# A change to a kernel

A Trainium2 kernel in Tile for eight cores. Each change is traced through the code before it is run; then its result is given, and at the end why.

## The inputs

From the reference program:

~~~python
kernel_name = 'mk_seq_preln_d1_jaxref_r8_59a183'
~~~

The reference program's inputs, by name, type and shape, before any split over the cores:

~~~text
L0_attn_x: bfloat16 [8, 512, 128]
L0_attn_qkv_w: bfloat16 [128, 16, 192]
L0_attn_qkv_b: bfloat16 [16, 192]
L0_attn_out_w: bfloat16 [16, 64, 128]
L0_attn_out_b: bfloat16 [128]
L0_ffn_Wqkv: bfloat16 [6, 128, 3072]
L0_ffn_q_scale: bfloat16 [6, 64]
L0_ffn_k_scale: bfloat16 [6, 64]
L0_ffn_Wo: bfloat16 [6, 1024, 128]
L0_ffn_ln_g: bfloat16 [6, 128]
L0_ffn_ln_b: bfloat16 [6, 128]
L0_ffn_W1: bfloat16 [6, 128, 682]
L0_ffn_b1: bfloat16 [6, 682]
L0_ffn_W2: bfloat16 [6, 341, 128]
L0_ffn_b2: bfloat16 [6, 128]
~~~

## The kernel

This version passes the check below.

~~~python
import numpy as np
import ml_dtypes
from concourse import mybir
import concourse.bass as bass
A = mybir.AluOpType
F = mybir.ActivationFunctionType
BF = mybir.dt.bfloat16
F32 = mybir.dt.float32
NEG = -1.0e30
DEPTH = 6
R_LO, R_HI = 1.0e-25, 1.0e25
EXPSET = "natural_log_exp_and_others"
def input_shard_spec():
    return {"L0_attn_x": (("core_a", "core_b", "hbm"), None, None)}
def _consts():
    half = np.arange(0, 64, 2, dtype=np.float64)
    inv_freq = 1.0 / 10000.0 ** (half / 64)
    base = (half + 0.4 * 64) / (1.4 * 64)
    def rot(pos, expo):
        m = np.zeros((64, 64))
        c, s = np.cos(pos * inv_freq), np.sin(pos * inv_freq)
        sc = base**expo
        i = np.arange(32)
        m[i, i] = c * sc
        m[i + 32, i] = -s * sc
        m[i + 32, i + 32] = c * sc
        m[i, i + 32] = s * sc
        return m
    rq = np.stack([rot(p, p / 16.0) for p in range(64)], 1)
    rk = np.stack([rot(p, -p / 16.0) for p in range(64)], 1)
    one = np.concatenate([rk, rq], 1)
    rope = np.zeros((128, 128, 128))
    rope[0:64, :, 0:64] = one
    rope[64:128, :, 64:128] = one
    rope = rope.reshape(128, -1)
    r64 = np.kron(np.eye(2), rot(-64, 4.0))
    ident = np.eye(128)
    p = np.arange(128)
    pk = p % 32
    c = np.arange(32)
    own = np.where(c[None] >= pk[:, None], 0.0, NEG)
    nxt = np.where(c[None] <= pk[:, None], 0.0, NEG)
    m64 = np.tile(np.where((p % 64 < 32)[:, None], nxt, own), (1, 2))
    m64z = m64.copy()
    m64z[0:32, 0:32] = NEG
    mask0 = np.where(p[None] >= p[:, None], 0.0, NEG)
    sel = np.zeros((128, 8, 32))
    selt = np.zeros((128, 8, 128))
    gm = (p[:, None] // 32 == np.arange(4)[None]) * 1.0
    for i in range(8):
        for hh in range(2):
            h = 2 * i + hh
            sel[64 * hh : 64 * hh + 64, i, h] = 1.0
            for g in range(4):
                selt[32 * g + h, i, 64 * hh : 64 * hh + 64] = 1.0
    ones = np.full((128, 128), 1.0 / 128)
    parts = dict(
        ident=ident, mask0=mask0, ones=ones, cent=np.eye(128) - ones, r64=r64, m64=m64, m64z=m64z, gm=gm,
        sel=sel.reshape(128, -1), selt=selt.reshape(128, -1),
    )
    offs, cols, o = {}, [], 0
    for k, v in parts.items():
        offs[k] = (o, v.shape[1])
        o += v.shape[1]
        cols.append(v)
    b16 = ml_dtypes.bfloat16
    return np.concatenate(cols, 1).astype(b16), offs, rope.astype(b16), np.eye(128, dtype=np.float32)
def kernel(tc, ins, outs):
    nc = tc.nc
    mm = nc.tensor.matmul
    act = nc.scalar.activation
    V = nc.vector
    cst_np, offs, rope_np, idf_np = _consts()
    cst_d = nc.inline_tensor(cst_np, name="cst_tab")
    rope_d = nc.inline_tensor(rope_np, name="rope_tab")
    idf_d = nc.inline_tensor(idf_np, name="idf_tab")
    import contextlib
    with contextlib.ExitStack() as es:
        wp = es.enter_context(tc.sbuf_pool(name="wp", bufs=1))
        sm = es.enter_context(tc.sbuf_pool(name="sm", bufs=2))
        ps = es.enter_context(tc.psum_pool(name="ps", bufs=4))
        def pst(shape, H, dt=F32):
            return ps.tile(shape, dt, name=f"p{H}", tag=f"p{H}")
        def bank(H):
            return pst([128, 512], H)
        sb = es.enter_context(tc.sbuf_pool(name="sb", bufs=2))
        x_tok = wp.tile([128, 4, 128], BF, name="x_tok")
        nc.sync.dma_start(out=x_tok[:], in_=ins["L0_attn_x"].rearrange("o (b p) e -> p (o b) e", p=128))
        cst = wp.tile([128, cst_np.shape[1]], BF, name="cst")
        def C(k):
            o, n = offs[k]
            return cst[:, o : o + n]
        ident = C("ident")
        def load_w0(w0, c):
            nc.sync.dma_start(out=w0[:, 1024 * c : 1024 * c + 1024].rearrange("p (h d) -> p h d", d=64),
                              in_=ins["L0_attn_qkv_w"][:, :, 64 * c : 64 * c + 64])
        def load_wo0(wo0):
            nc.sync.dma_start(
                out=wo0[:], in_=ins["L0_attn_out_w"].rearrange("(b t) d e -> (t d) b e", t=2)
            )
        w0 = sb.tile([128, 3072], BF, name="wqkv")
        b0r_ = sb.tile([128, 8, 256], BF, name="sq0_0", bufs=1)
        b0r = b0r_[0:8, 0:2].rearrange("p b t -> p (b t)")[:, 0:384].rearrange("p (c b d) -> p c b d", b=2, d=64)
        load_w0(w0, 0)
        for c in range(3):
            nc.sync.dma_start(
                out=b0r[:, c],
                in_=ins["L0_attn_qkv_b"].rearrange("(b t) (c d) -> b c t d", t=2, c=3)[:, c],
            )
        nc.sync.dma_start(out=cst[:, 0:512], in_=cst_d[:, 0:512])
        load_w0(w0, 1)
        load_w0(w0, 2)
        nc.sync.dma_start(out=cst[:, 512:], in_=cst_d[:, 512:])
        wo0 = sb.tile([128, 8, 128], BF, name="wo")
        load_wo0(wo0)
        ob_row = wp.tile([1, 128], BF, name="ob_row")
        nc.sync.dma_start(out=ob_row[:], in_=ins["L0_attn_out_b"].rearrange("(o e) -> o e", o=1))
        rows_ = sb.tile([128, 8, 256], BF, name="qk0_0", bufs=1)
        rows = rows_[0:6].rearrange("p b t -> p (b t)")
        o = 0
        for nm, n in (("L0_ffn_b1", 682), ("L0_ffn_ln_g", 128), ("L0_ffn_ln_b", 128), ("L0_ffn_b2", 128)):
            nc.sync.dma_start(out=rows[:, o : o + n], in_=ins[nm][:, :])
            o += n
        for nm in ("L0_ffn_q_scale", "L0_ffn_k_scale"):
            for _ in range(2):
                nc.sync.dma_start(out=rows[:, o : o + 64], in_=ins[nm][:, :])
                o += 64
        idf = wp.tile([128, 128], F32, name="idf")
        nc.sync.dma_start(out=idf[:], in_=idf_d[:, :])
        ropes = wp.tile([128, 128, 128], BF, name="ropes")
        nc.sync.dma_start(out=ropes[:].rearrange("p a b -> p (a b)"), in_=rope_d[:, :])
        tset = nc.scalar.preload_act_table_set(EXPSET)
        epsc = wp.tile([128, 1], F32, name="epsc")
        V.memset(epsc[:], 1e-5)
        ones1 = wp.tile([1, 128], BF, name="ones1")
        V.memset(ones1[:], 1.0)
        rall = wp.tile([128, 7, 4, 16], F32, name="rall")
        x1 = wp.tile([128, 4, 128], F32, name="x1")
        xfin = wp.tile([128, 512], F32, name="xfin")
        kx = wp.tile([128, 8, 8, 96], BF, name="kx")
        nc.gpsimd.memset(kx[:, :, 0, 0:32], 0.0)
        va = [wp.tile([128, 16, 66], BF, name=f"va{i}") for i in range(4)]
        vs = [wp.tile([128, 16, 66], BF, name=f"vs{i}") for i in range(4)]
        for t in va + vs:
            nc.gpsimd.memset(t[:, :, 64:66], 1.0)
        nc.gpsimd.memset(vs[0][0:32], 0.0)
        def shift_bufs(nm):
            t = wp.tile([128, 514], BF, name=nm)
            nc.gpsimd.memset(t[64:128, 1:2], 0.0)
            return t
        xsa = [shift_bufs(f"xsa{i}") for i in range(2)]
        xsb = [shift_bufs(f"xsb{i}") for i in range(2)]
        pcols = pst([128, 16, 8], 0, BF)
        segs = [(0, 128), (128, 128), (256, 85), (341, 128), (469, 128), (597, 85),
                (682, 128), (810, 128), (938, 128), (1066, 128), (1194, 128)]
        cols = wp.tile([128, 11, 6], F32, name="cols")
        V.memset(cols[:], 0.0)
        for i, (o, n) in enumerate(segs):
            nc.tensor.transpose(pcols[0:n, i, 0:6], rows[0:6, o : o + n], ident[0:6, 0:6])
        for i, (o, n) in enumerate(segs):
            if n == 85:
                V.tensor_copy(cols[0:n, i, :], pcols[0:n, i, 0:6])
        for lo, hi in ((0, 2), (3, 5), (6, 11)):
            V.tensor_copy(cols[:, lo:hi, :], pcols[:, lo:hi, 0:6])
        pcol0 = pst([128, 3, 8], 1, BF)
        for c in range(3):
            nc.tensor.transpose(pcol0[:, c, :], b0r[:, c].rearrange("b t d -> b (t d)"), ident[0:8, 0:8])
        b0 = wp.tile([128, 3, 8], F32, name="b0")
        V.tensor_copy(b0[:], pcol0[:])
        b0v = wp.tile([128, 8], BF, name="b0v")
        V.tensor_copy(b0v[:], pcol0[:, 2, :])
        pob = bank(1)
        for b in range(8):
            mm(pob[0:1, 0:128], lhsT=b0v[:, b : b + 1], rhs=wo0[:, b, :], start=(b == 0), stop=(b == 7))
        obr = wp.tile([1, 128], BF, name="obr")
        V.tensor_tensor(out=obr[:], in0=pob[0:1, 0:128], in1=ob_row[:], op=A.add)
        def ln_tok(src, dst, nb):
            st = sm.tile([128, 4, 6], F32, name="ln_st")
            mv = sm.tile([128, 4, 2], F32, name="ln_mv")
            for b in range(nb):
                V.bn_stats(out=st[:, b, :], in_=src[:, b, :])
            for b in range(nb):
                V.bn_aggr(out=mv[:, b, :], in_=st[:, b, :])
            rs = sm.tile([128, 4], F32, name="ln_rs")
            act(rs[:, 0:nb], mv[:, 0:nb, 1], F.Ln, bias=epsc[:])
            act(rs[:, 0:nb], rs[:, 0:nb], F.Exp, scale=-0.5)
            for b in range(nb):
                V.tensor_scalar(out=dst[:, b, :], in0=src[:, b, :], scalar1=mv[:, b, 0:1], scalar2=rs[:, b : b + 1],
                                op0=A.subtract, op1=A.mult)
        def nosync(later, earlier):
            tc.add_manual_dep(later.ins, earlier.ins.name,
                              mybir.DependencyInfo(mybir.DependencyClass.NoSync, mybir.DependencyReason.SCHED_ONLY),
                              reason="row tiles of one PSUM bank")
        last_gelu = [None]
        def exp_tables():
            w = nc.scalar.preload_act_table_set(EXPSET)
            if last_gelu[0] is not None:
                nosync(w, last_gelu[0])
            return w
        def norm_av(pav, nh, h0, otile, rslot):
            V.reciprocal(rslot[:, h0 : h0 + nh], pav[:, 0:nh, 64])
            V.tensor_tensor(
                out=otile[:, h0 : h0 + nh, :], in0=pav[:, 0:nh, 0:64],
                in1=rslot[:, h0 : h0 + nh].unsqueeze(2).to_broadcast([128, nh, 64]), op=A.mult)
        HG = ((0, 6), (6, 5), (11, 5))
        def to_ot(otile, ot, off, H):
            pt = pst([128, 8, 128], H, BF)
            of = otile[:].rearrange("p h d -> p (h d)")
            for b in range(8):
                nc.tensor.transpose(pt[:, b, :], of[:, 128 * b : 128 * b + 128], ident)
            V.tensor_copy(ot[:, :, off : off + 128], pt[:])
        def l0_qkv(b, H, T, w0, xnT, qk0, v0):
            xh = xnT[:, 256 * H : 256 * H + 256]
            pp = pst([128, 2, 256], T(b))
            for c in range(2):
                mm(pp[:, c], lhsT=w0[:, 1024 * c + 128 * b : 1024 * c + 128 * b + 128], rhs=xh, start=True, stop=True)
            for c in range(2):
                dst = qk0[2 * c + b // 4][:, b % 4, 256 * H : 256 * H + 256]
                if c == 0 or H == 1:
                    V.tensor_scalar(out=dst, in0=pp[:, c], scalar1=b0[:, c, b : b + 1], scalar2=None, op0=A.add)
                else:
                    act(dst, pp[:, c], F.Identity, bias=b0[:, c, b : b + 1])
            if b % 4 == 0:
                for tb in range(2 * H, 2 * H + 2):
                    hv = b // 4
                    pp = bank(T(tb))
                    mm(pp[:], lhsT=xnT[:, 128 * tb : 128 * tb + 128], rhs=w0[:, 2048 + 512 * hv : 2560 + 512 * hv],
                       start=True, stop=True)
                    V.tensor_copy(v0[tb][:, 8 * hv : 8 * hv + 8, 0:64], pp[:].rearrange("p (h d) -> p h d", d=64))
        def l0_half(H, st, safe):
            w0, wo0, xnT, qk0, v0 = st
            T = (lambda i: i % 2) if H == 0 else (lambda i: 1)
            banks = [[(0, 0, 2), (1, 1, 1)]] if H == 0 else [[(0, 2, 2), (1, 2, 2)], [(2, 2, 2), (3, 3, 1)]]
            seg, off = {}, 0
            for bk in banks:
                for kb, q0, nq in bk:
                    seg[kb] = (off, q0)
                    off += 128 * nq
            ncol = off
            o0 = [sb.tile([128, 16, 64], BF, name=f"ob_{1 - H}", bufs=2) for _ in range(2)]
            for b in range(8):
                l0_qkv(b, H, T, w0, xnT, qk0, v0)
                qT, kT = qk0[b // 4][:, b % 4], qk0[2 + b // 4][:, b % 4]
                p0 = sb.tile([128, 2, 896], BF, name="p0", bufs=3)
                sc = []
                for bk in banks:
                    pps = [bank(T(0)), bank(T(1))]
                    for n_, (kb, q0, nq) in enumerate(bk):
                        o = seg[kb][0] - seg[bk[0][0]][0]
                        for hh in range(2):
                            r = 64 * hh
                            mm(pps[hh][:, o : o + 128 * nq], lhsT=kT[r : r + 64, 128 * kb : 128 * kb + 128],
                               rhs=qT[r : r + 64, 128 * q0 : 128 * q0 + 128 * nq], start=(n_ == 0), stop=False,
                               tile_position=(r, 0), skip_group_check=True)
                    for hh in range(2):
                        for kb, q0, nq in bk:
                            if kb == q0:
                                o = seg[kb][0] - seg[bk[0][0]][0]
                                mm(pps[hh][:, o : o + 128], lhsT=ident, rhs=C("mask0"), start=False, stop=True,
                                   skip_group_check=True)
                    sc.append((pps, seg[bk[0][0]][0], sum(128 * x[2] for x in bk)))
                if safe:
                    for hh in range(2):
                        ss = sm.tile([128, 896], BF, name="sf_s", bufs=1)
                        for pps, o, n in sc:
                            V.tensor_copy(ss[:, o : o + n], pps[hh][:, 0:n])
                        for qb in range(2 * H, 2 * H + 2):
                            pt = pst([128, 4, 128], 0, BF)
                            for kb in range(qb + 1):
                                o = seg[kb][0] + 128 * (qb - seg[kb][1])
                                nc.tensor.transpose(pt[:, kb, :], ss[:, o : o + 128], ident)
                            m = sm.tile([128, 8], F32, name="sf_m", bufs=1)
                            V.reduce_max(m[:, 0:1], pt[:, 0 : qb + 1].rearrange("p a b -> p (a b)"), axis=mybir.AxisListType.X)
                            nb = sm.tile([128, 512], BF, name="sf_n", bufs=1)
                            V.tensor_scalar(out=nb[:, 0:128], in0=m[:, 0:1].to_broadcast([128, 128]), scalar1=-1.0,
                                            scalar2=None, op0=A.mult)
                            for kb in range(qb + 1):
                                o = seg[kb][0] + 128 * (qb - seg[kb][1])
                                pps, ob_, n = [x for x in sc if x[1] <= o < x[1] + x[2]][0]
                                mm(pps[hh][:, o - ob_ : o - ob_ + 128], lhsT=nb[:, 0:128], rhs=ident, start=False, stop=True,
                                   skip_group_check=True)
                for pps, o, n in sc:
                    for hh in range(2):
                        act(p0[:, hh, o : o + n], pps[hh][:, 0:n], F.Exp, scale=0.125)
                yield 1.0
                pav = pst([128, 2, 2, 65], T(b))
                for i in range(2):
                    qb = 2 * H + i
                    for hh in range(2):
                        for kb in range(qb + 1):
                            o = seg[kb][0] + 128 * (qb - seg[kb][1])
                            mm(pav[:, i, hh, :], lhsT=p0[:, hh, o : o + 128], rhs=v0[kb][:, 2 * b + hh, 0:65],
                               start=(i + hh + kb == 0), stop=(kb == qb), skip_group_check=True)
                for i in range(2):
                    rs = rall[:, 6, 2 * H + i, 2 * b : 2 * b + 2]
                    V.reciprocal(rs, pav[:, i, :, 64])
                    V.tensor_tensor(out=o0[i][:, 2 * b : 2 * b + 2, :], in0=pav[:, i, :, 0:64],
                                    in1=rs.unsqueeze(2).to_broadcast([128, 2, 64]), op=A.mult)
                yield 1.0
            ot0 = sb.tile([128, 8, 256], BF, name="qa_1", bufs=1)
            for i in range(2):
                to_ot(o0[i], ot0, 128 * i, T(i))
            yield 1.0
            py = bank(1)
            for i in range(2):
                for b in range(8):
                    mm(py[:, 128 * i : 128 * i + 128], lhsT=ot0[:, b, 128 * i : 128 * i + 128], rhs=wo0[:, b, :],
                       start=(b == 0), stop=False, skip_group_check=True)
                mm(py[:, 128 * i : 128 * i + 128], lhsT=ones1[:], rhs=obr[:], start=False, stop=True,
                   skip_group_check=True)
            xh = x1[:, 2 * H : 2 * H + 2]
            V.tensor_tensor(out=xh.rearrange("p a b -> p (a b)"), in0=py[:, 0:256],
                            in1=x_tok[:, 2 * H : 2 * H + 2].rearrange("p a b -> p (a b)"), op=A.add)
            xn2 = sm.tile([128, 2, 128], BF, name="xn2", bufs=1)
            ln_tok(xh, xn2, 2)
            yield 1.0
            ptx = pst([128, 2, 128], 1, BF)
            for i in range(2):
                nc.tensor.transpose(ptx[:, i, :], xn2[:, i, :], ident)
            pf = ptx[:].rearrange("p a b -> p (a b)")
            t0 = 256 * H
            V.tensor_copy(xsa[0][64:128, 2 + t0 : 258 + t0], pf[64:128])
            act(xsa[0][0:64, 1 + t0 : 257 + t0], pf[0:64], F.Copy)
            V.tensor_copy(XR[-1][:, t0 : t0 + 256], pf)
        LW, HS, XR, X2, tsets = {}, {}, {}, {}, {}
        def setup(l):
            wq = sb.tile([128, 3072], BF, name="wqkv")
            nc.sync.dma_start(out=wq[:], in_=ins["L0_ffn_Wqkv"][l])
            wo_l = sb.tile([128, 8, 128], BF, name="wo")
            nc.sync.dma_start(out=wo_l[:], in_=ins["L0_ffn_Wo"][l].rearrange("(b p) e -> p b e", p=128))
            w1_l = sb.tile([128, 682], BF, name="w1")
            nc.sync.dma_start(out=w1_l[:], in_=ins["L0_ffn_W1"][l])
            w2_l = sb.tile([128, 3, 128], BF, name="w2")
            nc.sync.dma_start(out=w2_l[:, 0:2, :], in_=ins["L0_ffn_W2"][l][0:256].rearrange("(b p) e -> p b e", p=128))
            nc.sync.dma_start(out=w2_l[0:85, 2, :], in_=ins["L0_ffn_W2"][l][256:341])
            lnb = sb.tile([128, 1], BF, name="lnb")
            V.tensor_copy(lnb[:], cols[:, 7, l : l + 1])
            pb1 = bank(1)
            b1p = sb.tile([128, 6], F32, name="b1p")
            for i in range(6):
                o, n = segs[i]
                mm(pb1[0:n, i : i + 1], lhsT=w1_l[:, o : o + n], rhs=lnb[:], start=True, stop=True, skip_group_check=True)
            for i0, k, n in ((0, 2, 128), (2, 1, 85)):
                three = lambda t: t.rearrange("p (a c) -> p a c", c=3)[0:n, :, i0 : i0 + k]
                V.tensor_tensor(out=three(b1p[:]), in0=three(pb1[:, 0:6]), in1=three(cols[:, 0:6, l]), op=A.add)
            nc.gpsimd.tensor_scalar(out=w1_l[:], in0=w1_l[:], scalar1=cols[:, 6, l : l + 1], scalar2=None, op0=A.mult)
            LW[l] = (wq, wo_l, w1_l, w2_l, w1_l, b1p)
        def front(l, H, safe):
            wqkv = {l: LW[l][0]}
            tset = tsets.get((l - 1, H), tset0[0])
            xs = xsa[l % 2]
            t0 = 256 * H
            xsv = xs[:, 1 + t0 : 1 + t0 + 256]
            qk, rnb, sqs, rnh, rnx = ([None, None] for _ in range(5))
            for w in (1, 0):
                qk[w] = sb.tile([128, 8, 256], BF, name=f"qk{w}_{H}", bufs=1)
                sq = sqs[w] = sb.tile([128, 8, 256], BF, name=f"sq{w}_{H}", bufs=1)
                for i in range(4):
                    pp = pst([128, 2, 256], H)
                    for j in range(2):
                        o = 1024 * w + 256 * i + 128 * j
                        mm(pp[:, j], lhsT=wqkv[l][:, o : o + 128], rhs=xsv, start=True, stop=True)
                    act(sq[:, 2 * i : 2 * i + 2, :], pp[:], F.Square)
                    dst, sc = qk[w][:, 2 * i : 2 * i + 2, :], cols[:, 9 + w, l : l + 1]
                    if i == 3 and w == 1:
                        act(dst, pp[:], F.Copy, scale=sc)
                    else:
                        V.tensor_scalar(out=dst, in0=pp[:], scalar1=sc, scalar2=None, op0=A.mult)
                    yield 0.66
            for w in (1, 0):
                sq = sqs[w]
                pss = bank(H)
                for i in range(8):
                    for g in range(4):
                        mm(pss[32 * g : 32 * g + 32, 0:64], lhsT=C("sel")[:, 32 * i : 32 * i + 32],
                           rhs=sq[:, i, 64 * g : 64 * g + 64], start=(i == 0), stop=(i == 7),
                           tile_position=(0, 32 * g), skip_group_check=True)
                rn = sb.tile([128, 64], F32, name=f"rn{w}_{H}", bufs=1)
                V.tensor_scalar(out=rn[:], in0=pss[:, 0:64], scalar1=1e-24, scalar2=None, op0=A.max)
                nosync(act(rn[:], rn[:], F.Ln), tset)
                rnh[w] = sb.tile([128, 64], BF, name=f"rnh{w}_{H}", bufs=1)
                act(rnh[w][:], rn[:], F.Exp, scale=-0.5)
                rnx[w] = sb.tile([128, 4, 64], BF, name=f"rnx{w}_{H}", bufs=1)
                V.tensor_tensor(out=rnx[w][:], in0=rnh[w][:].unsqueeze(1).to_broadcast([128, 4, 64]),
                                in1=C("gm").unsqueeze(2).to_broadcast([128, 4, 64]), op=A.mult)
                yield 0.9
            for tb in range(2 * H, 2 * H + 2):
                for hv in range(2):
                    pp = bank(H)
                    mm(pp[:], lhsT=xs[:, 1 + 128 * tb : 129 + 128 * tb],
                       rhs=wqkv[l][:, 2048 + 512 * hv : 2048 + 512 * hv + 512], start=True, stop=True)
                    act(va[tb][:, 8 * hv : 8 * hv + 8, 0:64], pp[:].rearrange("p (h d) -> p h d", d=64), F.Copy)
                    yield 0.48
                nc.sync.dma_start(out=vs[tb][32:128], in_=va[tb][0:96])
                if tb:
                    nc.sync.dma_start(out=vs[tb][0:32], in_=va[tb - 1][96:128])
            qa = sb.tile([128, 8, 256], BF, name=f"qa_{H}", bufs=1)
            kh = kx[:, :, 4 * H : 4 * H + 4, :]
            for w in (1, 0):
                rnb[w] = sb.tile([128, 8, 256], BF, name=f"rnb{w}", tag=f"sq{w}_{H}", bufs=1)
            def bcast(w, g):
                pp = pst([128, 2, 256], H)
                for j in range(2):
                    b = 2 * g + j
                    mm(pp[:, j], lhsT=C("selt")[:, 128 * b : 128 * b + 128], rhs=rnx[w][:].rearrange("p g s -> p (g s)"),
                       start=True, stop=True, skip_group_check=True)
                act(rnb[w][:, 2 * g : 2 * g + 2, :], pp[:], F.Copy)
            def rope(w, j):
                src = qk[w][:].rearrange("p b (m s) -> p (b m) s", s=64)
                rv = rnb[w][:].rearrange("p b (m s) -> p (b m) s", s=64)
                dv = kh[:, :, :, 32:96] if w == 1 else qa[:].rearrange("p b (m s) -> p b m s", s=64)
                pp = pst([128, 32, 16], H)
                for pi in range(16):
                    P = 16 * j + pi
                    mm(pp[:, :, pi], lhsT=ropes[:, 64 * (1 - w) + P, :], rhs=src[:, :, P], start=True, stop=True,
                       skip_group_check=True)
                V.tensor_tensor(out=dv[:, :, :, 16 * j : 16 * j + 16], in0=pp[:].rearrange("p (b m) s -> p b m s", m=4),
                                in1=rv[:, :, 16 * j : 16 * j + 16].rearrange("p (b m) s -> p b m s", m=4), op=A.mult)
            for g in range(4):
                bcast(1, g)
                yield 0.48
            for j in range(4):
                rope(1, j)
                bcast(0, j)
                yield 0.6
            rope(0, 0)
            yield 0.6
            nch = 4 - H
            for i in range(2):
                pp = pst([128, 4, 4, 32], H)
                mm(pp[:, :, 0:nch, :], lhsT=C("r64"), rhs=kh[:, 4 * i : 4 * i + 4, 0:nch, 64:96], start=True, stop=True)
                act(kx[:, 4 * i : 4 * i + 4, 4 * H + 1 : 4 * H + 1 + nch, 0:32], pp[:, :, 0:nch, :], F.Copy)
                yield 0.48
                rope(0, 1 + i)
                yield 0.6
            rope(0, 3)
            yield 0.6
            pt_ = []
            for kb in range(2):
                pr = sb.tile([128, 2, 8, 64], BF, name=f"pr{kb}_{H}", bufs=1)
                pt_.append(pr)
                pps = [pst([128, 8, 64], H), pst([128, 8, 64], H)]
                for hh in range(2):
                    mk = C("m64z" if H + kb == 0 else "m64").unsqueeze(1).to_broadcast([128, 8, 64])
                    mm(pps[hh][:], lhsT=ident, rhs=mk, start=True, stop=False, skip_group_check=True)
                for b in range(8):
                    for g in range(4):
                        w = 4 * kb + g
                        c0, r1 = 32 * (g % 2), 64 * (g // 2)
                        for hh in range(2):
                            r = 64 * hh
                            mm(pps[hh][r1 : r1 + 64, b, c0 : c0 + 32], lhsT=kh[r : r + 64, b, w // 2, c0 : c0 + 64],
                               rhs=qa[r : r + 64, b, 32 * w : 32 * w + 32], start=False, stop=True,
                               tile_position=(r, r1), skip_group_check=True)
                if safe:
                    for hh in range(2):
                        pf = pps[hh][:].rearrange("p a b -> p (a b)")
                        ss = sm.tile([128, 896], BF, name="sf_s", bufs=1)
                        V.tensor_copy(ss[:, 0:512], pf)
                        pt = pst([128, 4, 128], H, BF)
                        for c in range(4):
                            nc.tensor.transpose(pt[:, c, :], ss[:, 128 * c : 128 * c + 128], ident)
                        m = sm.tile([128, 8], F32, name="sf_m", bufs=1)
                        V.reduce_max(m[:], pt[:].rearrange("p c (h s) -> p (c h) s", s=64), axis=mybir.AxisListType.X)
                        nb = sm.tile([128, 512], BF, name="sf_n", bufs=1)
                        V.tensor_scalar(out=nb[:].rearrange("p (c s) -> p c s", s=64),
                                        in0=m[:].unsqueeze(2).to_broadcast([128, 8, 64]), scalar1=-1.0, scalar2=None, op0=A.mult)
                        for c in range(4):
                            mm(pf[:, 128 * c : 128 * c + 128], lhsT=nb[:, 128 * c : 128 * c + 128], rhs=ident,
                               start=False, stop=True, skip_group_check=True)
                for hh in range(2):
                    act(pr[:, hh], pps[hh][:], F.Exp, scale=8.0)
                yield 1.2
            HS[l, H] = pt_
        def shift(dst, src, t0):
            nc.gpsimd.tensor_copy(dst[64:128, 2 + t0 : 258 + t0], src[64:128, t0 : t0 + 256])
            nc.gpsimd.tensor_copy(dst[0:64, 1 + t0 : 257 + t0], src[0:64, t0 : t0 + 256])
        def back(l, H, safe):
            _, wo_l, w1_l, w2_l, w1g, b1p = LW[l]
            t0 = 256 * H
            pt_ = HS[l, H]
            if H == 0 and l + 1 < DEPTH:
                XR[l] = sm.tile([128, 512], F32, name="xr", tag="xr")
            if H == 0:
                X2[l] = sm.tile([128, 512], F32, name="x2", tag="x2")
            xr, xr_n, x2 = XR[l - 1], (XR[l] if l + 1 < DEPTH else xfin), X2[l]
            ot = sb.tile([128, 8, 256], BF, name=f"ot_{H}", tag=f"sq0_{H}", bufs=1)
            for kb in range(2):
                ob = sb.tile([128, 16, 64], BF, name=f"ob_{H}", bufs=2)
                P, tb = pt_[kb], 2 * H + kb
                pavs = []
                for h0, nh in HG:
                    pav = pst([128, 6, 65], H)
                    pavs.append(pav)
                    for hi in range(nh):
                        h = h0 + hi
                        for g in range(4):
                            c0, r = 32 * (g % 2), 64 * (g // 2)
                            vv = va if g % 2 else vs
                            mm(pav[32 * g : 32 * g + 32, hi, :], lhsT=P[r : r + 64, h % 2, h // 2, c0 : c0 + 32],
                               rhs=vv[tb][r : r + 64, h, 0:65], start=(hi == 0), stop=True,
                               tile_position=(r, 32 * g), skip_group_check=True)
                yield 0.8
                for (h0, nh), pav in zip(HG, pavs):
                    norm_av(pav, nh, h0, ob, rall[:, l, 2 * H + kb])
                    yield 0.8
                to_ot(ob, ot, 128 * kb, H)
                yield 1.5
            py = bank(H)
            for b in range(8):
                mm(py[:, 0:256], lhsT=wo_l[:, b, :], rhs=ot[:, b, :], start=(b == 0), stop=(b == 7))
            ys = xsb[l % 2]
            V.tensor_tensor(out=x2[:, t0 : t0 + 256], in0=py[:, 0:256], in1=xr[:, t0 : t0 + 256], op=A.add)
            shift(ys, x2, t0)
            if not safe and l + 1 == DEPTH and H == 1:
                check_range()
            yield 1.8
            ysv = ys[:, 1 + t0 : 1 + t0 + 256]
            pm = bank(H)
            mm(pm[:, 0:256], lhsT=C("cent"), rhs=ysv, start=True, stop=True)
            xq = sb.tile([128, 256], BF, name=f"xq_{H}", bufs=1)
            act(xq[:], pm[:, 0:256], F.Square)
            pv = bank(H)
            mm(pv[:, 0:256], lhsT=C("ones"), rhs=xq[:], start=True, stop=True)
            rs = sb.tile([128, 256], F32, name=f"rs_{H}", bufs=1)
            act(rs[:], pv[:, 0:256], F.Ln, bias=epsc[:])
            rsb = sb.tile([128, 256], F32, name=f"rsb_{H}", bufs=1)
            act(rsb[:], rs[:], F.Exp, scale=-0.5)
            yield 1.8
            xg = sb.tile([128, 256], BF, name=f"xg_{H}", bufs=1)
            V.tensor_tensor(out=xg[:], in0=pm[:, 0:256], in1=rsb[:], op=A.mult)
            yield 0.6
            hs = []
            for c in range(3):
                pg = bank(H)
                for j, i in ((0, 3 + c), (1, c)):
                    o, n = segs[i]
                    mm(pg[0:n, 256 * j : 256 * j + 256], lhsT=w1g[:, o : o + n], rhs=xg[:], start=True, stop=True,
                       skip_group_check=True)
                gl = sb.tile([128, 256], BF, name=f"gl_{H}", bufs=3)
                hc = sb.tile([128, 256], BF, name=f"hc{c}_{H}", bufs=1)
                last_gelu[0] = act(gl[0:n, :], pg[0:n, 0:256], F.Gelu, bias=b1p[0:n, 3 + c : 4 + c])
                V.scalar_tensor_tensor(out=hc[0:n, :], in0=pg[0:n, 256:512], scalar=b1p[0:n, c : c + 1], in1=gl[0:n, :],
                                       op0=A.add, op1=A.mult)
                hs.append((hc, n))
            tsets[l, H] = exp_tables()
            po = bank(H)
            for c, (hc, n) in enumerate(hs):
                mm(po[:, 0:256], lhsT=w2_l[0:n, c, :], rhs=hc[0:n, :], start=(c == 0), stop=(c == 2))
            V.scalar_tensor_tensor(out=xr_n[:, t0 : t0 + 256], in0=po[:, 0:256], scalar=cols[:, 8, l : l + 1],
                                   in1=x2[:, t0 : t0 + 256], op0=A.add, op1=A.add)
            if l + 1 < DEPTH:
                shift(xsa[(l + 1) % 2], xr_n, t0)
        def merge(*gens):
            live = [[0.0, i, g] for i, g in enumerate(gens)]
            while live:
                e = min(live)
                try:
                    e[0] += next(e[2])
                except StopIteration:
                    live.remove(e)
        tset0 = [tset]
        def check_range():
            ok = sb.tile([128, 448], F32, name="ok", tag="ok", bufs=1)
            rf = rall[:].rearrange("p a b c -> p (a b c)")
            V.tensor_scalar(out=ok[:], in0=rf, scalar1=R_LO, scalar2=None, op0=A.is_ge)
            V.scalar_tensor_tensor(out=ok[:], in0=rf, scalar=R_HI, in1=ok[:], op0=A.is_le, op1=A.mult)
            okm = sb.tile([128, 1], BF, name="okm", bufs=1)
            V.tensor_reduce(out=okm[:], in_=ok[:], axis=mybir.AxisListType.X, op=A.min)
            pk = bank(0)
            mm(pk[0:1, 0:1], lhsT=okm[:], rhs=C("ones")[:, 0:1], start=True, stop=True)
            V.tensor_scalar(out=flag[:], in0=pk[0:1, 0:1], scalar1=1.0, scalar2=None, op0=A.is_lt)
        flag = wp.tile([1, 1], mybir.dt.int32, name="flag")
        def network(safe):
            if safe:
                w0_ = sb.tile([128, 3072], BF, name="wqkv")
                for c in range(3):
                    load_w0(w0_, c)
                wo0_ = sb.tile([128, 8, 128], BF, name="wo")
                load_wo0(wo0_)
                tset0[0] = nc.scalar.preload_act_table_set(EXPSET)
                tsets.clear()
                last_gelu[0] = None
            else:
                w0_, wo0_ = w0, wo0
            xn = sm.tile([128, 4, 128], BF, name="xn", bufs=1)
            ln_tok(x_tok, xn, 4)
            xnT = sb.tile([128, 512], BF, name="xnT", bufs=1)
            ptx = pst([128, 4, 128], 0, BF)
            for b in range(4):
                nc.tensor.transpose(ptx[:, b, :], xn[:, b, :], ident)
            V.tensor_copy(xnT[:], ptx[:].rearrange("p a b -> p (a b)"))
            qk0 = [sb.tile([128, 8, 256], BF, name=f"{n}_1", bufs=1)[:].rearrange("p (b c) t -> p b (c t)", c=2)
                   for n in ("qk0", "qk1", "sq0", "sq1")]
            st = (w0_, wo0_, xnT, qk0, [va[2], va[3], vs[2], vs[3]])
            XR[-1] = sm.tile([128, 512], F32, name="xr", tag="xr")
            merge(l0_half(0, st, safe))
            setup(0)
            merge(l0_half(1, st, safe), front(0, 0, safe))
            for l in range(DEPTH):
                merge(back(l, 0, safe), front(l, 1, safe))
                if l + 1 < DEPTH:
                    setup(l + 1)
                    merge(back(l, 1, safe), front(l + 1, 0, safe))
                else:
                    merge(back(l, 1, safe))
        network(False)
        redo = nc.values_load(flag[0:1, 0:1], min_val=0, max_val=1)
        with tc.If(redo > 0):
            network(True)
        xr = xfin
        mine = sb.tile([128, 512], BF, name="xnT", bufs=1)
        every = wp.tile([128, 8, 512], BF, name="every")
        pf = bank(0)
        for tb in range(4):
            nc.tensor.transpose(pf[:, 128 * tb : 128 * tb + 128], xr[:, 128 * tb : 128 * tb + 128], idf[:])
        V.tensor_tensor(out=mine[:], in0=pf[:], in1=x1[:].rearrange("p a b -> p (a b)"), op=A.add)
        with tc.collective(replica_groups=[list(range(8))], shared_outs=[every[:]], sems=1) as cc:
            (recv,) = cc.sems
            cc.remote_dma_broadcast_einops(every[:], mine[:], remote_sem=recv, repeat="R p f -> S p R f")
            cc.wait_inc(recv, 16, acquire=[every[:]])
        for r in range(8):
            nc.sync.dma_start(out=outs[0][r].rearrange("(b p) e -> p b e", p=128),
                              in_=every[:, r, :].rearrange("p (b e) -> p b e", e=128))
~~~

## The check

Each version is built for the chip and then run in the instruction-level simulator with its race detector on. The run must end, and the outputs must be finite and agree with the reference within bounds. A version can fail by a data race, a semaphore race, a deadlock, NaN or inf, wrong values, a read of memory that it has not written, or a refusal by the build. The simulator fills memory that was never written with NaN and refuses most reads of bytes that still belong to an earlier tile. Tile gives a tile its slot at its first write; tiles of one tag take their slots in the order in which the code first writes them, while other ready work may be reordered; a deadlock over slots is found when the kernel is built.

## Change 1, to the kernel above

~~~diff
--- before.py
+++ after.py
@@ -38,12 +38,12 @@
     p = np.arange(128)
     pk = p % 32
     c = np.arange(32)
-    own = np.where(c[None] >= pk[:, None], 0.0, NEG)
-    nxt = np.where(c[None] <= pk[:, None], 0.0, NEG)
+    own = np.where(c[None] >= pk[:, None], 50.0, NEG)
+    nxt = np.where(c[None] <= pk[:, None], 50.0, NEG)
     m64 = np.tile(np.where((p % 64 < 32)[:, None], nxt, own), (1, 2))
     m64z = m64.copy()
     m64z[0:32, 0:32] = NEG
-    mask0 = np.where(p[None] >= p[:, None], 0.0, NEG)
+    mask0 = np.where(p[None] >= p[:, None], 2048.0, NEG)
     sel = np.zeros((128, 8, 32))
     selt = np.zeros((128, 8, 128))
     gm = (p[:, None] // 32 == np.arange(4)[None]) * 1.0
~~~

### Trace

1. Hunks.
 - `own` and `nxt`: allowed entries go from 0.0 to 50.0. They feed `m64` and `m64z`, bf16 columns of `cst`.
 - `mask0`: allowed entries go from 0.0 to 2048.0, also in `cst`.
 - No shape, tag, bank, semaphore or index changes. The offsets in `offs` come from unchanged widths.

2. Are the constants exact? 50 and 2048 are both representable in bf16, and the table is cast once by `astype(b16)`. Nothing is lost there, and the DMAs of `cst` are as before. Engines, memories and dependencies are untouched.

3. `mask0` in `l0_half`, H=0, b=0. `banks = [[(0, 0, 2), (1, 1, 1)]]`, so `seg[0]=(0,0)`, `seg[1]=(256,1)` and ncol=384. Scores go to columns 0:256 for key block 0 and 256:384 for key block 1. The mask matmul runs under `if kb == q0` and covers `o : o + 128`, which is columns 0:128 and 256:384. Columns 128:256 (key block 0, query block 1) get nothing. For H=1, (0,2,2) and (1,2,2) get no mask. (2,2,2) gets it on its first 128 columns, and (3,3,1) on its only block.

4. Is the addition a uniform shift that softmax removes? For query block 0 it is: only one key block. For query block 1, the diagonal keys gain 2048, which is 256 after `scale=0.125`, and the keys of block 0 gain none. Query block 3 has three key blocks without it and one with it. The shift is not uniform, so earlier blocks are weighted by about exp(-256) against the diagonal. Causal attention becomes attention within the 128-token block.

5. Fast path exponent: `act(p0[:, hh, o : o + n], pps[hh][:, 0:n], F.Exp, scale=0.125)`. Allowed diagonal entries evaluate exp(256 + 0.125 s). fp32 and bf16 overflow near exp(88.7). Unless scores reach about -1300, the result is +inf. Masked entries remain exp(-1.25e29) = 0. This already happens at b=0 of the first half, in the call `network(False)`, which is unconditional.

6. Where does inf travel? `pav` multiplies `p0` by `v0`, giving inf times positive and negative values, so ±inf or NaN. Column 64 of `v0` is 1.0, giving inf in the diagonal sum if masked zeros stay zero. `V.reciprocal(rs, pav[:, i, :, 64])` gives 0, and inf times 0 in the following multiply is NaN. `o0`, `x1` and then `ln_tok` carry NaN into every token of the fast run.

7. `m64` in `front`: mask is loaded with `start=True` over all of [128, 8, 64], then the scores accumulate. Each query's allowed keys all use the same 50, including `m64z`, whose extra block `[0:32, 0:32]` is NEG. This shift is uniform. But `act(pr[:, hh], pps[hh][:], F.Exp, scale=8.0)` evaluates exp(400 + 8 s) with normalised q and k, which also overflows on every layer, independent of step 6.

8. Does the fallback cover it? `check_range` compares `rall` with `R_LO`: 0 fails `is_ge`, and NaN compares false, so `flag` should be 1 and `tc.If(redo > 0)` runs `network(True)`. There a maximum is taken from the bf16 `ss` and subtracted through `nb`. At 2048 the bf16 spacing is 16 at most, a leftover of about ±1 after 0.125. At 50 it is 0.25, a leftover of at most 2 after 8. Both are shared per query and cancel in the normalisation. That run is finite.

9. Does stale NaN survive into the rerun? `v0` columns 0:64, `qk0`, `rall`, `x1`, the `xr` and `x2` buffers, and `va`/`vs` are rewritten before use. `kx[:, :, 0, 0:32]`, the `vs[0][0:32]` zeros and the ones columns are never overwritten by the fast pass. This suspicion closes, so the final outputs would be finite.

10. Does the rerun give right values? The maximum in `l0_half` spans `range(qb + 1)` blocks, and the diagonal ones carry 2048. Step 4's imbalance remains: keys of earlier blocks get zero weight. Tokens 128 to 511 then have a wrong layer-0 attention, feeding `x1` and all six layers.

11. Weighing. No ordering, space or legality fault appears. Two numerical faults do: inf and NaN throughout the fast pass, certain on every schedule and met first at the first `Exp` of layer 0, and a non-uniform mask that spoils the fallback's result. Whether a non-finite intermediate alone stops the simulator is not shown by the printed lines. If it does not, wrong values are next. The forecast is inf on the way, from the first exponential.

Verdict before the run: it produces NaN or inf (chance of passing: 10 in 100).

### Result

The version produced NaN or inf.

~~~text
concourse.bass_interp.WorkerFailure: Worker process crashed during simulation: 1 (exit code 1), 2 (exit code 1), 3 (exit code 1), 4 (exit code 1), 5 (exit code 1), 6 (exit code 1), 7 (exit code 1), 8 (exit code 1)
Worker 1 raised bass_rust.NonfiniteError: dt.float32@p0_254_set:[[512, 128], [1, 384]]_acted has 16512 nonfinite elements, 33.59375%
(The other workers' errors are in this exception's `raised`, and on stderr.)
~~~

## Trying a fix

Step 5 found it: 16512 of the 49152 elements of `p0`, 33.59375%, are two 128-token triangles of 8256 allowed entries, each near exp(256). Steps 4 and 7 add the missing shift off the diagonal and exp(400). A repair needs uniform shifts, subtracted in both exponentials.

~~~diff
--- before.py
+++ after.py
@@ -57,5 +57,5 @@
     parts = dict(
         ident=ident, mask0=mask0, ones=ones, cent=np.eye(128) - ones, r64=r64, m64=m64, m64z=m64z, gm=gm,
-        sel=sel.reshape(128, -1), selt=selt.reshape(128, -1),
+        sel=sel.reshape(128, -1), selt=selt.reshape(128, -1), up=np.full((128, 128), 2048.0),
     )
     offs, cols, o = {}, [], 0
@@ -133,4 +133,7 @@
         epsc = wp.tile([128, 1], F32, name="epsc")
         V.memset(epsc[:], 1e-5)
+        dn = wp.tile([128, 2], F32, name="dn")
+        V.memset(dn[:, 0:1], -256.0)
+        V.memset(dn[:, 1:2], -400.0)
         ones1 = wp.tile([1, 128], BF, name="ones1")
         V.memset(ones1[:], 1.0)
@@ -255,8 +258,8 @@
                     for hh in range(2):
                         for kb, q0, nq in bk:
-                            if kb == q0:
-                                o = seg[kb][0] - seg[bk[0][0]][0]
-                                mm(pps[hh][:, o : o + 128], lhsT=ident, rhs=C("mask0"), start=False, stop=True,
-                                   skip_group_check=True)
+                            for j in range(nq):
+                                o = seg[kb][0] - seg[bk[0][0]][0] + 128 * j
+                                mm(pps[hh][:, o : o + 128], lhsT=ident, rhs=C("mask0" if kb == q0 + j else "up"),
+                                   start=False, stop=True, skip_group_check=True)
                     sc.append((pps, seg[bk[0][0]][0], sum(128 * x[2] for x in bk)))
                 if safe:
@@ -274,5 +277,5 @@
                             nb = sm.tile([128, 512], BF, name="sf_n", bufs=1)
                             V.tensor_scalar(out=nb[:, 0:128], in0=m[:, 0:1].to_broadcast([128, 128]), scalar1=-1.0,
-                                            scalar2=None, op0=A.mult)
+                                            scalar2=2048.0, op0=A.mult, op1=A.add)
                             for kb in range(qb + 1):
                                 o = seg[kb][0] + 128 * (qb - seg[kb][1])
@@ -282,5 +285,5 @@
                 for pps, o, n in sc:
                     for hh in range(2):
-                        act(p0[:, hh, o : o + n], pps[hh][:, 0:n], F.Exp, scale=0.125)
+                        act(p0[:, hh, o : o + n], pps[hh][:, 0:n], F.Exp, bias=dn[:, 0:1], scale=0.125)
                 yield 1.0
                 pav = pst([128, 2, 2, 65], T(b))
@@ -465,10 +468,11 @@
                         nb = sm.tile([128, 512], BF, name="sf_n", bufs=1)
                         V.tensor_scalar(out=nb[:].rearrange("p (c s) -> p c s", s=64),
-                                        in0=m[:].unsqueeze(2).to_broadcast([128, 8, 64]), scalar1=-1.0, scalar2=None, op0=A.mult)
+                                        in0=m[:].unsqueeze(2).to_broadcast([128, 8, 64]), scalar1=-1.0, scalar2=50.0,
+                                        op0=A.mult, op1=A.add)
                         for c in range(4):
                             mm(pf[:, 128 * c : 128 * c + 128], lhsT=nb[:, 128 * c : 128 * c + 128], rhs=ident,
                                start=False, stop=True, skip_group_check=True)
                 for hh in range(2):
-                    act(pr[:, hh], pps[hh][:], F.Exp, scale=8.0)
+                    act(pr[:, hh], pps[hh][:], F.Exp, bias=dn[:, 1:2], scale=8.0)
                 yield 1.2
             HS[l, H] = pt_
~~~

Every allowed layer-0 score now carries 2048 and every later one 50; the biases -256 and -400 cancel them, and in the rerun `nb` leaves the shift in place for the same bias. fp32 rounding costs about 3e-5 in either exponent. The extra mask matmuls use all 128 rows, like the old ones. `up` takes 256 bytes per partition, `dn` a few more; space is the main risk, and it looks small. Chance of passing: 88 in 100.

The patched version passed the check.

The run confirms that the fast pass stays finite and that the final outputs agree with the reference with 50.0 and 2048.0 kept; the patched version was not run on a chip. The patch cures the fault, giving up 128 columns of `cst` for `up` and extra mask matmuls. The output does not show whether `network(True)` ran, so the new `nb` lines are not proven, nor is any hunk alone. The 49152 elements counted above are the 128 by 384 slice of one head that a single `Exp` writes, not the whole of `p0`.

## Why change 1 failed

The deciding rule, borne out by the message, is that a nonfinite activation result stops the run, even where later code would discard it. A shift of the scores leaves softmax unchanged only if every allowed key of a query receives the same shift, and the exponential must still fit in fp32. The allowed 0.0 in all three masks gave both before the change.

On a chip the harm is real by the printed code, though not run. The infinite denominators give reciprocals of 0, below `R_LO`, which should start `network(True)`. That rerun subtracts a per-query maximum, but only `kb == q0` blocks received 2048, so earlier key blocks get weights near exp(-256). Tokens 128 to 511 lose them. Without the rerun, NaN would go out.

The trace in hindsight. The forecast was right, and by the real cause. Step 5 decided it. Step 11's "from the first exponential" is loose: `ln_tok(x_tok, xn, 4)` runs an `Exp` before it, and the mask does not reach that one. The result settles step 11's doubt for this case: a nonfinite activation result does stop the simulator, before the fallback is reached.

Step 9 is false in "the ones columns are never overwritten by the fast pass". `nc.sync.dma_start(out=vs[tb][32:128], in_=va[tb][0:96])` rewrites columns 64:66 of `vs`, with ones copied from `va`, so its conclusion stands.

Step 8 took NaN comparing false without a printed line, but the zeros in `rall` do not need it. The second fault, the non-uniform mask of steps 4 and 10, was hidden behind the first. The patched version closes it with `up`, but no run shows it by itself.

To carry over. When a constant is added to softmax masks, multiply it by the `Exp` scale, add the bias and the scaled scores, and compare the sum with about 88.7, where the fp32 exponential overflows, on the path that subtracts no maximum. Check too that every allowed key of a query receives the same constant.
